# A change to a kernel

A Trainium2 kernel in Tile for eight cores. Each change is traced through the code before it is run; then its result is given, and at the end why.

## The inputs

From the reference program:

~~~python
kernel_name = 'mk_conv_preact_d2_conv_nhwc128_61e03d'
~~~

The reference program's inputs, by name, type and shape, before any split over the cores:

~~~text
x: bfloat16 [32, 56, 56, 128]
L0_conv_rpb_table: bfloat16 [169, 4]
L0_conv_w_qkv: bfloat16 [384, 128]
L0_conv_w_proj: bfloat16 [128, 128]
L0_conv_b_proj: bfloat16 [128]
L1_conv_w0: bfloat16 [128, 128, 32]
L1_conv_w1: bfloat16 [128, 128, 32]
L1_conv_W1: bfloat16 [128, 512]
L1_conv_b1: bfloat16 [512]
L1_conv_W2: bfloat16 [512, 128]
L1_conv_b2: bfloat16 [128]
~~~

## The kernel

This version passes the check below.

~~~python
import numpy as np
import ml_dtypes
from concourse import bass, mybir, libnrt
from concourse.libnrt import PhysicalAddress
BF = mybir.dt.bfloat16
F32 = mybir.dt.float32
ET = mybir.EngineType
ACT = mybir.ActivationFunctionType
ALU = mybir.AluOpType
AX = mybir.AxisListType
NIMG = 4
NM = 32
GROUPS = [list(range(8))]
def input_shard_spec():
    return {"x": (("core_a", "core_b", "hbm"), None, None, None)}
def _consts():
    bf = ml_dtypes.bfloat16
    parts = {}
    parts["ident"] = np.eye(128, dtype=np.float32)
    j2 = np.zeros((128, 128), np.float32)
    for j in range(49):
        j2[48 - j, j] = 1.0
        j2[48 - j, 64 + j] = 1.0
    parts["flip"] = j2
    n = np.arange(56)
    D = np.sqrt(2.0 / 56) * np.cos(np.pi * (2 * n[:, None] + 1) * np.arange(NM)[None, :] / 112.0)
    D[:, 0] = np.sqrt(1.0 / 56)
    R = D[(n + 3) % 56]
    fh = np.zeros((128, 64), np.float32)
    for a in range(2):
        fh[a * 56:(a + 1) * 56, a * NM:(a + 1) * NM] = R
    parts["fwd"] = fh
    valid = np.zeros((128, 1), np.float32)
    valid[0:49] = valid[64:113] = 1.0
    parts["valid"] = np.repeat(valid, 16, 1)
    reg = np.array([1, 1, 1, 1, 2, 2, 2])
    ii, jj = np.meshgrid(np.arange(7), np.arange(7), indexing="ij")
    ii, jj = ii.reshape(-1), jj.reshape(-1)
    def m(bottom, right):
        r = (reg[ii] if bottom else 0 * ii) * 10 + (reg[jj] if right else 0 * jj)
        return (r[:, None] == r[None, :]).astype(np.float32)
    mask = np.zeros((128, 2, 4, 49), np.float32)
    for v in range(2):
        for p in range(4):
            mask[0:49, v, p] = m(False, v == 1)
            mask[64:113, v, p] = m(p == 3, v == 1)
    parts["mask"] = mask.reshape(128, -1)
    ch = np.zeros((4, NM, 4, 56), np.float32)
    for a in range(4):
        ch[a, :, a, :] = R.T
    parts["invh"] = ch.reshape(128, 224)
    cw = np.zeros((4, NM, 7, 4, 2, 4), np.float32)
    for b in range(7):
        for j in range(4):
            for half in range(2):
                for r in range(4):
                    cw[r, :, b, j, half, r] = R[half * 28 + 4 * b + j]
    parts["invw"] = cw.reshape(128, 7 * 32)
    where, off = {}, 0
    for k, v in parts.items():
        where[k] = (off, v.shape[1])
        off += v.shape[1]
    table = np.concatenate(list(parts.values()), 1).astype(bf)
    g = np.kron(np.eye(32), np.ones((4, 4))) / (4.0 * 3136.0)
    return table, where, g.astype(np.float32)
def _rolled(x, j0=0, j1=28):
    lead = (slice(None),) * (len(x.shape) - 3)
    for p0, r0, nr in ((0, 3, 53), (53, 0, 3)):
        for half, lo, hi, w0 in ((0, 0, 28, 3), (1, 0, 25, 31), (1, 25, 28, -25)):
            lo, hi = max(lo, j0), min(hi, j1)
            if lo < hi:
                yield slice(half * 56 + p0, half * 56 + p0 + nr), slice(lo, hi), x[lead + (slice(r0, r0 + nr), slice(w0 + lo, w0 + hi), slice(None))]
def kernel(tc, ins, outs):
    nc = tc.nc
    x, out = ins["x"], outs[0]
    land = [nc.dram_tensor(f"land{i}", [8, 112, 28 * 128], BF) for i in range(NIMG)]
    scr = [nc.dram_tensor(f"scr{i}", [2, 56, 28, 128], BF) for i in range(NIMG)]
    table, where, gmat = _consts()
    ctab = nc.inline_tensor(table, name="c_table")
    cgind = nc.inline_tensor(gmat, name="c_gind")
    consts = tc.sbuf_pool(name="consts", bufs=1)
    keep = consts.__enter__()
    pool1 = tc.sbuf_pool(name="p1", bufs=1)
    sb = pool1.__enter__()
    psum1 = tc.psum_pool(name="ps1", bufs=1)
    ps = psum1.__enter__()
    xs = [keep.tile([112, 28, 128], BF, name=f"x_{i}") for i in range(NIMG)]
    def load_x(i, engines):
        for k, (p_, t_, src) in enumerate(_rolled(x[i])):
            engines[k % len(engines)].dma_start(out=xs[i][p_, t_, :], in_=src)
    load_x(0, [nc.sync, nc.scalar])
    ones = keep.tile([112, 1], BF, name="ones")
    nc.vector.memset(ones[:], 1.0)
    mhalf = keep.tile([128, 1], F32, name="mhalf")
    nc.vector.memset(mhalf[:], -0.5)
    tbl = keep.tile([128, table.shape[1]], BF, name="tbl")
    cut = where["valid"][0] + 16
    nc.scalar.dma_start(out=tbl[:, 0:cut], in_=ctab[:, 0:cut])
    wraw = sb.tile([128, 3, 128], BF, name="wraw")
    nc.sync.dma_start(out=wraw[:], in_=ins["L0_conv_w_qkv"][:].rearrange("(t d) c -> d t c", t=3))
    gind = keep.tile([128, 128], F32, name="gind")
    nc.scalar.dma_start(out=gind[:], in_=cgind[:])
    wpraw = sb.tile([128, 128], BF, name="wpraw")
    nc.sync.dma_start(out=wpraw[:], in_=ins["L0_conv_w_proj"][:])
    tab = keep.tile([49, 7, 28], BF, name="tab")
    for a in range(7):
        src = bass.AP(tensor=ins["L0_conv_rpb_table"], offset=a * 13 * 4, ap=[[4, 7], [52, 7], [1, 28]])
        (nc.sync if a % 2 else nc.scalar).dma_start(out=tab[a * 7:(a + 1) * 7, :, :], in_=src)
    nc.sync.dma_start(out=tbl[:, cut:], in_=ctab[:, cut:])
    def part(name):
        o, n = where[name]
        return tbl[:, o:o + n]
    ident, flip, valid = part("ident"), part("flip"), part("valid")
    fwd, invh, invw = part("fwd")[0:112], part("invh"), part("invw")
    mask = part("mask").rearrange("p (v q i) -> p v q i", v=2, q=4)
    load_x(1, [nc.sync])
    brow = keep.tile([112, 2, 128], BF, name="brow")
    for k, key in enumerate(("L0_conv_b_proj", "L1_conv_b2")):
        nc.sync.dma_start(out=brow[:, k, :], in_=bass.AP(tensor=ins[key], offset=0, ap=[[0, 112], [1, 128]]))
    colr = keep.tile([128, 5], BF, name="colr")
    nc.sync.dma_start(out=colr[:, 0:4], in_=ins["L1_conv_b1"][:].rearrange("(k p) -> p k", p=128))
    nc.sync.dma_start(out=colr[:, 4:5], in_=ins["L0_conv_b_proj"][:].rearrange("(p k) -> p k", k=1))
    w1 = keep.tile([128, 512], BF, name="w1")
    nc.sync.dma_start(out=w1[:], in_=ins["L1_conv_W1"][:])
    w2 = keep.tile([128, 4, 128], BF, name="w2")
    nc.sync.dma_start(out=w2[:], in_=ins["L1_conv_W2"][:].rearrange("(k p) o -> p k o", p=128))
    wm = [keep.tile([128, NM, 128], BF, name=f"wm{k}") for k in range(2)]
    rall = keep.tile([128, NIMG * 8 * 16], F32, name="rall")
    cols = keep.tile([128, 5], F32, name="cols")
    b1 = cols[:, 0:4]
    bsum = keep.tile([112, 128], F32, name="bsum")
    crow = [keep.tile([112, 128], F32, name=f"crow{i}") for i in range(NIMG)]
    ccol = [keep.tile([128, 2], F32, name=f"ccol{i}") for i in range(NIMG)]
    def fourier_tiles(pool, k):
        d = {"x1w": pool.tile([112, 28, 128], BF, name=f"x1w{k}")}
        d["F"] = [pool.tile([128, NM, 56], BF, name=f"F{k}{a}") for a in range(2)]
        d["YT"] = pool.tile([128, 2, 56, NM], BF, name=f"YT{k}")
        d["Y"] = pool.tile([128, 2, 14, 128], BF, name=f"Y{k}")
        return d
    sets = [fourier_tiles(keep, 0)]
    mraw = keep.tile([128, 128, NM], BF, name="mraw")
    NV, NP = 4, 2
    vts = [sb.tile([128, 4, 4, 33], BF, name=f"vt{k}") for k in range(NV)]
    p2s = [sb.tile([128, 16, 128], BF, name=f"pbd{k}") for k in range(NP)]
    xTs = [sb.tile([128, 64, 64], BF, name=f"xT{k}") for k in range(2)]
    kTs = [sb.tile([128, 4 * 392 + 16], BF, name=f"kT{k}") for k in range(3)]
    qms = [sb.tile([128, 4, 4 * 392], BF, name=f"qm{k}") for k in range(2)]
    nc.vector.memset(xTs[0][:, :, 49:64], 0.0)
    for k in range(2):
        nc.gpsimd.memset(qms[k][:].rearrange("p h t -> p (h t)").bitcast(F32), 0.0)
    for k in range(3):
        nc.gpsimd.memset(kTs[k][:, 1568:1584], 0.0)
    for k in range(NP):
        nc.gpsimd.memset(p2s[k][:].rearrange("p g t -> p (g t)").bitcast(F32), 0.0)
        nc.gpsimd.memset(p2s[k][0:64, :, 49:64], 1.0)
        nc.gpsimd.memset(p2s[k][64:128, :, 113:128], 1.0)
    nc.gpsimd.memset(xTs[1][:, :, 49:64], 0.0)
    def gram(gp, xt, j0, j1):
        for j in range(j0, j1):
            nc.tensor.matmul(gp[:, 0:128], lhsT=xt[:, j, :], rhs=xt[:, j, :], start=(j == 0), stop=(j == 27), skip_group_check=True)
            nc.tensor.matmul(gp[:, 128:129], lhsT=xt[:, j, :], rhs=ones[:], start=False, stop=(j == 27), skip_group_check=True)
    class Stats:
        def __init__(self, pool, ps, bufs, shift=None):
            self.pool, self.ps, self.bufs, self.shift = pool, ps, bufs, shift
        def start(self):
            self.gp = self.ps.tile([128, 130], F32, name="g", tag="m", bufs=self.bufs)
        def sums(self):
            pool, gp = self.pool, self.gp
            junk = pool.tile([128, 128], F32, name="junk", bufs=1)
            st = pool.tile([128, 2], F32, name="st", bufs=2)
            nc.vector.tensor_tensor(junk[:], gp[:, 0:128], ident, ALU.mult)
            nc.vector.tensor_copy(st[:, 1:2], gp[:, 128:129])
            nc.vector.tensor_reduce(st[:, 0:1], junk[:], AX.X, ALU.add)
            if self.shift is not None:
                c, nc_ = self.shift
                u = pool.tile([128, 1], F32, name="shu", bufs=2)
                nc.vector.scalar_tensor_tensor(u[:], in0=st[:, 1:2], scalar=2.0, in1=nc_, op0=ALU.mult, op1=ALU.add)
                nc.vector.tensor_tensor(st[:, 1:2], st[:, 1:2], nc_, ALU.add)
                nc.vector.scalar_tensor_tensor(st[:, 0:1], in0=u[:], scalar=c, in1=st[:, 0:1], op0=ALU.mult, op1=ALU.add)
            self.st = st
        def average(self):
            self.mp = self.ps.tile([128, 2], F32, name="mp", tag="m", bufs=self.bufs)
            nc.tensor.matmul(self.mp[:], lhsT=gind[:], rhs=self.st[:], start=True, stop=True)
        def root(self):
            pool = self.pool
            mv = pool.tile([128, 2], F32, name="mv", bufs=2)
            r = pool.tile([128, 1], F32, name="r", bufs=2)
            var = pool.tile([128, 1], F32, name="var", bufs=2)
            nc.vector.tensor_copy(mv[:], self.mp[:])
            nc.vector.tensor_tensor(var[:], mv[:, 1:2], mv[:, 1:2], ALU.mult)
            nc.vector.tensor_tensor(var[:], mv[:, 0:1], var[:], ALU.subtract)
            nc.vector.tensor_scalar(var[:], var[:], 0.0, 1e-5, ALU.max, ALU.add)
            nc.gpsimd.tensor_tensor(r[:], var[:], mhalf[:], ALU.pow)
            self.r, self.mv = r, mv
    wT = sb.tile([128, 384], BF, name="wT")
    wpT = sb.tile([128, 128], BF, name="wpT")
    ebt = sb.tile([128, 2, 4, 4, 49], BF, name="ebt")
    img = [dict() for _ in range(NIMG)]
    fimg = [dict() for _ in range(NIMG)]
    def setup_weights():
        tp = ps.tile([128, 512], BF, name="wtp", tag="m", bufs=4)
        for t in range(3):
            nc.tensor.transpose(tp[:, t * 128:(t + 1) * 128], wraw[:, t, :], ident)
        nc.tensor.transpose(tp[:, 384:512], wpraw[:], ident)
        nc.vector.tensor_copy(wT[:], tp[:, 0:384])
        nc.vector.tensor_copy(wpT[:], tp[:, 384:512])
    def setup_bias():
        bp = ps.tile([128, 196], F32, name="bp", tag="m", bufs=4)
        nc.tensor.matmul(bp[:], lhsT=flip[0:49], rhs=tab[:].rearrange("p a b -> p (a b)"), start=True, stop=True)
        eb = sb.tile([128, 4, 49], BF, name="eb")
        nc.scalar.activation(eb[:], bp[:].rearrange("p (i h) -> p h i", h=4), ACT.Exp)
        for v in range(2):
            for p in range(4):
                nc.vector.tensor_tensor(ebt[:, v, p], eb[:], mask[:, v, p].unsqueeze(1).broadcast_to([128, 4, 49]), ALU.mult)
        for k in range(NV):
            nc.vector.tensor_copy(vts[k][:].rearrange("p q h e -> p (q h) e")[:, :, 32], valid)
    def gram_part(i, j0, j1):
        d = img[i]
        if j0 == 0:
            d["stats"] = Stats(sb, ps, 4)
            d["stats"].start()
        gram(d["stats"].gp, xs[i], j0, j1)
    def weights_a(i):
        d = img[i]
        d["stats"].root()
    def weights_b(i):
        d = img[i]
        r, mv = d["stats"].r, d["stats"].mv
        ws = sb.tile([128, 384], BF, name="ws", bufs=2)
        nmu = sb.tile([128, 1], BF, name="nmu", bufs=2)
        nc.vector.tensor_scalar(nmu[:], mv[:, 1:2], -1.0, None, ALU.mult)
        nc.vector.tensor_scalar(ws[:, 0:128], wT[:, 0:128], r[:], 32.0 ** -0.5, ALU.mult, ALU.mult)
        nc.vector.tensor_scalar(ws[:, 128:384], wT[:, 128:384], r[:], None, ALU.mult)
        d["ws"], d["nmu"] = ws, nmu
    def weights_c(i):
        d = img[i]
        ws, nmu = d["ws"], d["nmu"]
        bq = ps.tile([128, 2], F32, name="bq", tag="m", bufs=4)
        nc.tensor.matmul(bq[:, 0:1], lhsT=ws[:, 0:128], rhs=nmu[:], start=True, stop=True)
        nc.tensor.matmul(bq[:, 1:2], lhsT=ws[:, 256:384], rhs=nmu[:], start=True, stop=True)
        bqv = sb.tile([128, 1], F32, name="bqv", bufs=2)
        nc.vector.tensor_copy(bqv[:], bq[:, 0:1])
        vb = sb.tile([128, 112], BF, name="vb", bufs=2)
        nc.vector.tensor_copy(vb[:], bq[:, 1:2].broadcast_to([128, 112]))
        d["bq"], d["vb"] = bqv, vb
    def constants(i):
        vb = img[i]["vb"]
        cp = ps.tile([128, 129], F32, name="cp", tag="m", bufs=4)
        nc.tensor.matmul(cp[0:112, 0:128], lhsT=vb[:], rhs=wpT[:], start=True, stop=True, skip_group_check=True)
        nc.tensor.matmul(cp[:, 128:129], lhsT=wpT[:], rhs=vb[:, 0:1], start=True, stop=True, skip_group_check=True)
        nc.vector.tensor_tensor(crow[i][:], cp[0:112, 0:128], bsum[:], ALU.add)
        nc.vector.tensor_tensor(ccol[i][:, 0:1], cp[:, 128:129], cols[:, 4:5], ALU.add)
        nc.vector.tensor_scalar(ccol[i][:, 1:2], ccol[i][:, 0:1], 3136.0, None, ALU.mult)
    def xT_part(i, q):
        tp = ps.tile([128, 7, 2, 56], BF, name="xtp", tag="m", bufs=4)
        for j in range(7):
            nc.tensor.transpose(tp[:, j].rearrange("p a b -> p (a b)"), xs[i][:, q * 7 + j, :], ident[0:112, 0:112])
        xT = xTs[i % 2]
        for a in range(2):
            s = 2 * q + a
            dst = xT[:, s * 8:s * 8 + 8, 0:49].rearrange("p w (i j) -> p w i j", j=7)
            src = tp[:, :, a].rearrange("p j (w i) -> p w i j", i=7)
            if a:
                nc.vector.tensor_copy(dst, src)
            else:
                nc.scalar.copy(dst, src)
    def qk(i, s, direct=False):
        d = img[i]
        hf = 2 * i + s // 4
        if s % 4 == 0 and not direct:
            d["qT"] = sb.tile([128, 1568], BF, name="qT", bufs=2)
        kT, qm, ws = kTs[hf % 3], qms[hf % 2], d["ws"]
        c0 = (s % 4) * 392
        rhs = xTs[i % 2][:, s * 8:s * 8 + 8, 0:49]
        qp = ps.tile([128, 392], F32, name="qp", tag="m", bufs=4)
        nc.tensor.matmul(qp[:], lhsT=ws[:, 0:128], rhs=rhs, start=True, stop=True)
        if direct:
            for h in range(4):
                b = slice(32 * h, 32 * h + 32)
                if h < 2:
                    nc.scalar.activation(qm[b, h, c0:c0 + 392], qp[b], ACT.Identity, bias=d["bq"][b])
                else:
                    nc.vector.tensor_scalar(qm[b, h, c0:c0 + 392], qp[b], d["bq"][b], None, ALU.add)
        else:
            nc.scalar.activation(d["qT"][:, c0:c0 + 392], qp[:], ACT.Identity, bias=d["bq"][:])
        kp = ps.tile([128, 392], F32, name="kp", tag="m", bufs=4)
        nc.tensor.matmul(kp[:], lhsT=ws[:, 128:256], rhs=rhs, start=True, stop=True)
        nc.vector.tensor_copy(kT[:, c0:c0 + 392], kp[:])
        if s % 4 == 3 and not direct:
            for h in range(4):
                nc.sync.dma_start(out=qm[32 * h:32 * h + 32, h, :], in_=d["qT"][32 * h:32 * h + 32, :])
    def vee(u):
        i, s = divmod(u, 8)
        vt = vts[u % NV]
        vp = ps.tile([128, 4, 128], F32, name="vp", tag="m", bufs=4)
        for p in range(4):
            w = s * 8 + 2 * p
            nc.tensor.matmul(vp[:, p, :], lhsT=xTs[i % 2][:, w:w + 2, :].rearrange("c w t -> c (w t)"), rhs=img[i]["ws"][:, 256:384], start=True, stop=True)
        nc.scalar.copy(vt[:].rearrange("p q h e -> p (q h) e")[:, :, 0:32], vp[:].rearrange("p q (h e) -> p (q h) e", e=32))
    st = {}
    def scores(u):
        i, s = divmod(u, 8)
        hf = u // 4
        sp = ps.tile([128, 2, 512], F32, name="sp", tag="s", bufs=1)
        for p in range(4):
            for ab in range(2):
                c = ((s % 4) * 8 + 2 * p + ab) * 49
                nc.tensor.matmul(sp[64 * ab:64 * ab + 64, p // 2, (p % 2) * 196:(p % 2) * 196 + 196],
                                 lhsT=kTs[hf % 3][:, c:c + 64], rhs=qms[hf % 2][:, :, c:c + 49], start=True, stop=True)
        pe = sb.tile([128, 16, 49], BF, name="pe", bufs=2)
        nc.scalar.activation(pe[:].rearrange("p (b g) t -> p b (g t)", b=2), sp[:, :, 0:392], ACT.Exp)
        st["pe", u] = pe
    def mult(u):
        pe = st.pop(("pe", u))
        ebv = ebt[:, 1 if u % 8 == 7 else 0].rearrange("p q h t -> p (q h) t")
        p2 = p2s[u % NP]
        nc.gpsimd.tensor_tensor(p2[0:64, :, 0:49], pe[0:64], ebv[0:64], ALU.mult)
        nc.vector.tensor_tensor(p2[64:128, :, 64:113], pe[64:128], ebv[64:128], ALU.mult)
    def attend(u):
        p2, vt = p2s[u % NP], vts[u % NV]
        op = ps.tile([128, 2, 512], F32, name="op", tag="o", bufs=1)
        for p in range(4):
            for h in range(4):
                c = (p % 2) * 132 + h * 33
                nc.tensor.matmul(op[:, p // 2, c:c + 33], lhsT=p2[:, p * 4 + h, :], rhs=vt[:, p, h, :], start=True, stop=True)
        ov = op[:, :, 0:264].rearrange("p b (g e) -> p b g e", e=33)
        rr = rall[:, u * 16:u * 16 + 16].rearrange("p (b g) -> p b g", b=2)
        nc.vector.reciprocal(rr, ov[:, :, :, 32])
        ob = sb.tile([128, 2, 8, 32], BF, name="ob", bufs=2)
        nc.vector.tensor_tensor(ob[:], ov[:, :, :, 0:32], rr.unsqueeze(3).broadcast_to([128, 2, 8, 32]), ALU.mult)
        st["ob", u] = ob
    def oT_part(u):
        i, s = divmod(u, 8)
        d = img[i]
        if s == 0:
            d["oT"] = sb.tile([128, 28, 2, 56], BF, name="oT", bufs=2)
        ob = st.pop(("ob", u))
        tp = ps.tile([128, 4, 128], BF, name="otp", tag="m", bufs=4)
        for p in range(4):
            nc.tensor.transpose(tp[:, p, :], ob[:].rearrange("p b g e -> p (b g e)")[:, p * 128:(p + 1) * 128], ident)
        src = tp[:].rearrange("c p (a t) -> c (p a) t", a=2)[:, :, 0:49].rearrange("c w (i j) -> c j w i", j=7)
        q = s // 2
        dst = d["oT"][:, 7 * q:7 * q + 7, s % 2, :].rearrange("c j (w i) -> c j w i", i=7)
        nc.scalar.copy(dst, src)
    def proj(i, b):
        d = img[i]
        pp = ps.tile([112, 4, 128], F32, name="pp", tag="m", bufs=4)
        for j in range(4):
            nc.tensor.matmul(pp[:, j, :], lhsT=d["oT"][:, 4 * b + j].rearrange("c a h -> c (a h)"), rhs=wpT[:], start=True, stop=True)
        nc.vector.tensor_tensor(xs[i][:, 4 * b:4 * b + 4, :], pp[:], xs[i][:, 4 * b:4 * b + 4, :], ALU.add)
        if b == 6:
            nc.sync.dma_start(out=scr[i][:].rearrange("a h j c -> (a h) (j c)"), in_=xs[i][:].rearrange("p j c -> p (j c)"))
    def load_w(i):
        d = fimg[i]
        d.update(sets[i % 2])
        for a in range(2):
            for half in range(2):
                p0 = a * 56 + half * 28
                nc.sync.dma_start(out=d["x1w"][p0:p0 + 28, :, :], in_=scr[i][half, a::2].rearrange("n j c -> j n c"))
        d["src"] = (d["x1w"], xs[i])
    def dct(ps, bufs, i, a, b):
        n = 8 if b < 3 else 4
        d = fimg[i]
        F, src = d["F"][a], d["src"][a]
        fp = ps.tile([128, 16, NM], F32, name="fp", tag="m", bufs=bufs)
        for k in range(n):
            nc.tensor.matmul(fp[:, 2 * k:2 * k + 2, :].rearrange("c a m -> c (a m)"), lhsT=src[:, 8 * b + k, :], rhs=fwd, start=True, stop=True)
        dst = F[:, :, 16 * b:16 * b + 2 * n].rearrange("c m t -> c t m")
        if b % 2:
            nc.vector.tensor_scalar(dst, fp[:, 0:2 * n, :], d["stats"].r[:], None, ALU.mult)
        else:
            nc.scalar.activation(dst, fp[:, 0:2 * n, :], ACT.Identity, scale=d["stats"].r[:])
        if b == 3:
            nc.vector.tensor_scalar(F[:, 0, :], F[:, 0, :], d["dc"][:], None, ALU.add)
    def mix(ps, bufs, i, a, b):
        d = fimg[i]
        mp = ps.tile([128, 8, 56], F32, name="mix", tag="m", bufs=bufs)
        for k in range(8):
            nc.tensor.matmul(mp[:, k, :], lhsT=wm[a][:, 8 * b + k, :], rhs=d["F"][a][:, 8 * b + k, :], start=True, stop=True)
        dst = d["YT"][:, a, :, 8 * b:8 * b + 8].rearrange("o t m -> o m t")
        if b % 2:
            nc.vector.tensor_copy(dst, mp[:])
        else:
            nc.scalar.copy(dst, mp[:])
    def flipY(ps, bufs, i, a, b):
        d = fimg[i]
        tp = ps.tile([128, 7, 128], BF, name="ytp", tag="m", bufs=bufs)
        yf = d["YT"][:, a].rearrange("o t m -> o (t m)")
        for k in range(7):
            g = 7 * b + k
            nc.tensor.transpose(tp[:, k, :], yf[:, g * 128:(g + 1) * 128], ident)
        if b % 2:
            nc.vector.tensor_copy(d["Y"][:, a, 7 * b:7 * b + 7, :], tp[:])
        else:
            nc.scalar.copy(d["Y"][:, a, 7 * b:7 * b + 7, :], tp[:])
    def dc(pool, i):
        d = fimg[i]
        r, mv = d["stats"].r, d["stats"].mv
        d["dc"] = pool.tile([128, 1], F32, name="dc", bufs=2)
        nc.vector.tensor_tensor(d["dc"][:], ccol[i][:, 0:1], mv[:, 1:2], ALU.subtract)
        nc.vector.tensor_scalar(d["dc"][:], d["dc"][:], r[:], 56.0 ** 0.5, ALU.mult, ALU.mult)
    def prologue(pool, ps, bufs, i):
        d = fimg[i]
        d["stats"] = S = Stats(pool, ps, bufs, (ccol[i][:, 0:1], ccol[i][:, 1:2]))
        def first():
            S.start()
            gram(S.gp, xs[i], 0, 14)
        yield first
        yield lambda: gram(S.gp, xs[i], 14, 28)
        yield S.sums
        yield S.average
        yield S.root
        yield lambda: dc(pool, i)
        for a in (1, 0):
            for b in range(4):
                yield lambda a=a, b=b: dct(ps, bufs, i, a, b)
        yield lambda: nc.gpsimd.tensor_tensor(xs[i][:], xs[i][:], crow[i][:].unsqueeze(1).broadcast_to([112, 28, 128]), ALU.add)
        for a in (1, 0):
            for b in range(4):
                yield lambda a=a, b=b: mix(ps, bufs, i, a, b)
        for a in (1, 0):
            for b in range(2):
                yield lambda a=a, b=b: flipY(ps, bufs, i, a, b)
    eng = {ET.PE, ET.Activation, ET.DVE, ET.Pool}
    NU = NIMG * 8
    PROJ = {5: (0,), 7: (1,), 8: (2,), 9: (3,), 10: (4,), 11: (5, 6)}
    with tc.manual_schedule(engines=eng):
        gram_part(0, 0, 28)
        setup_weights()
        img[0]["stats"].sums()
        xT_part(0, 0)
        img[0]["stats"].average()
        weights_a(0)
        xT_part(0, 1)
        weights_b(0)
        setup_bias()
        weights_c(0)
        for s in range(4):
            qk(0, s, direct=True)
        xT_part(0, 2)
        xT_part(0, 3)
        vee(0)
        scores(0)
        load_x(2, [nc.sync])
        qk(0, 4)
        late = []
        for t in range(NU + 4):
            i, k = divmod(t, 8)
            nx = i + 1
            if 0 <= t - 2 < NU:
                attend(t - 2)
            if 0 <= t - 1 < NU:
                mult(t - 1)
            if t + 1 < NU:
                vee(t + 1)
            if t == 0:
                gram_part(1, 0, 28)
            if nx < NIMG:
                if k == 0:
                    img[nx]["stats"].sums()
                if k == 1:
                    img[nx]["stats"].average()
                    weights_a(nx)
                if k == 2:
                    weights_b(nx)
                    xT_part(nx, 0)
                if k == 3:
                    weights_c(nx)
                if 3 <= k < 6:
                    xT_part(nx, k - 2)
            if t == 2:
                constants(0)
            if nx < NIMG and k == 6:
                constants(nx)
            if t > 0 and t + 5 < NU + 1 and t + 4 < NU:
                qk(*divmod(t + 4, 8))
            if nx + 1 < NIMG and k >= 4:
                gram_part(nx + 1, 7 * (k - 4), 7 * (k - 3))
            for pi in (i - 1, i):
                if 0 <= pi < NIMG:
                    for b in PROJ.get(t - 8 * pi, ()):
                        proj(pi, b)
            if 0 <= t - 3 < NU:
                oT_part(t - 3)
            if 0 < t < NU:
                scores(t)
            for _ in range((len(late) + NU + 3 - t) // (NU + 4 - t)):
                late.pop(0)()
            if t == 0:
                nc.vector.tensor_copy(cols[:], colr[:])
                nc.vector.tensor_tensor(bsum[:], brow[:, 0, :], brow[:, 1, :], ALU.add)
            if t == 3:
                load_x(3, [nc.sync])
            if t in (4, 13):
                nc.sync.dma_start(out=mraw[:], in_=ins[f"L1_conv_w{t // 13}"][:])
            if t in range(6, 12) or t in range(15, 21):
                w, o = (0, t - 6) if t < 14 else (1, t - 15)
                o0, o1 = o * 128 // 6 // 2 * 2, (o + 1) * 128 // 6 // 2 * 2
                nc.gpsimd.tensor_copy(wm[w][:, :, o0:o1], mraw[:, o0:o1, :].rearrange("i o m -> i m o"))
            if t == 21:
                load_w(0)
            if t == 25:
                late = list(prologue(sb, ps, 4, 0))
    psum1.__exit__(None, None, None)
    pool1.__exit__(None, None, None)
    CUTS = [(28,)] * (NIMG - 1) + [(8, 16, 24, 28)]
    with (
        tc.sbuf_pool(name="p2", bufs=1) as sb,
        tc.psum_pool(name="ps2", bufs=1) as ps,
        tc.collective(replica_groups=GROUPS, shared_outs=[t[:] for t in land], sems=sum(len(c) for c in CUTS)) as cc,
    ):
        sets.append(fourier_tiles(sb, 1))
        sem = list(cc.sems)
        def idct(i, b):
            Y = fimg[i]["Y"]
            ip = ps.tile([128, 448], F32, name="ip", tag="i", bufs=1)
            for g in range(2):
                nc.tensor.matmul(ip[:, g * 224:(g + 1) * 224], lhsT=Y[:, 1, 2 * b + g, :], rhs=invh, start=(g == 0), stop=False, skip_group_check=True)
            for g in range(14):
                o_ = ip[:].rearrange("o (j a h) -> o j a h", j=4, a=2)[:, :, :, 4 * g:4 * g + 4]
                nc.tensor.matmul(o_, lhsT=Y[:, 0, g, :], rhs=invw[:, 32 * b:32 * b + 32].rearrange("p (j a h) -> p j a h", j=4, a=2),
                                 start=False, stop=(g == 13), skip_group_check=True)
            hT = sb.tile([128, 448], BF, name="hT", bufs=2)
            nc.scalar.copy(hT[:], ip[:])
            fimg[i]["hT", b] = hT
        def ffn1(i, b):
            hT = fimg[i].pop(("hT", b))
            h1 = sb.tile([128, 4, 448], BF, name="h1", bufs=2)
            for k in range(4):
                fp = ps.tile([128, 448], F32, name="f1", tag="f", bufs=3)
                nc.tensor.matmul(fp[:], lhsT=w1[:, k * 128:(k + 1) * 128], rhs=hT[:], start=True, stop=True)
                if k % 2 == 0:
                    nc.scalar.activation(h1[:, k, :], fp[:], ACT.Relu, bias=b1[:, k:k + 1])
                else:
                    nc.vector.tensor_scalar(h1[:, k, :], fp[:], b1[:, k:k + 1], 0.0, ALU.add, ALU.max)
            fimg[i]["h1", b] = h1
        def ffn2(i, b):
            h1 = fimg[i].pop(("h1", b))
            if b == 0:
                fimg[i]["ot"] = sb.tile([112, 28, 128], BF, name="ot", bufs=2)
            op = ps.tile([112, 4, 128], F32, name="f2", tag="f2", bufs=1)
            for j in range(4):
                for k in range(4):
                    nc.tensor.matmul(op[:, j, :], lhsT=h1[:, k, j * 112:(j + 1) * 112], rhs=w2[:, k, :], start=(k == 0), stop=(k == 3), skip_group_check=True)
            nc.vector.tensor_tensor(fimg[i]["ot"][:, 4 * b:4 * b + 4, :], op[:], xs[i][:, 4 * b:4 * b + 4, :], ALU.add)
        with tc.manual_schedule(engines={ET.PE, ET.Activation, ET.DVE}):
            idct(0, 0)
            for i in range(NIMG):
                fill = []
                if i + 1 < NIMG:
                    load_w(i + 1)
                    fill = list(prologue(sb, ps, 3, i + 1))
                n = len(fill)
                j0 = 0
                for b in range(7):
                    part_ = fill[n * b // 7:n * (b + 1) // 7]
                    m = len(part_)
                    ffn1(i, b)
                    for f in part_[:m // 2]:
                        f()
                    if b + 1 < 7:
                        idct(i, b + 1)
                    elif i + 1 < NIMG:
                        pass
                    for f in part_[m // 2:]:
                        f()
                    ffn2(i, b)
                    if 4 * b + 4 in CUTS[i]:
                        if b == 6 and i + 1 < NIMG:
                            idct(i + 1, 0)
                        _gather(tc, cc, i, sem.pop(0), fimg[i]["ot"], land[i], out, j0, 4 * b + 4)
                        j0 = 4 * b + 4
    consts.__exit__(None, None, None)
def _gather(tc, cc, i, sem, ot, land, out, j0, j1):
    nc = tc.nc
    for arm in tc.SwitchCoreId([ET.Pool]):
        rank = arm.logical % 8
        root = arm.logical - rank
        phys = lambda l: libnrt.logical_to_physical_core_id(l, arm.node_id_4, trn_type="TRN2")
        dphys = phys(root)
        dpa = PhysicalAddress.from_phys(dphys, node_id=arm.node_id_4)
        if rank:
            mask = libnrt.get_dma_mask_from_physical(arm.pa.phys % 128, dphys % 128)
            dst = land[rank].rearrange("p (j c) -> p j c", c=128)[:, j0:j1, :]
            cc.remote_dma(dst, ot[:, j0:j1, :], remote_sem=sem, pid=dpa.pnc, routing_id=dpa.rid, dma_engine_mask=mask)
        else:
            total = sum(bin(libnrt.get_dma_mask_from_physical(phys(root + r) % 128, dphys % 128)).count("1") for r in range(1, 8))
            cc.wait_entry_barrier(synchronizes=[land[:]])
            cc.wait_inc(sem, total, acquire=[land[:]])
    lv = land[:].rearrange("r p (j c) -> r p j c", c=128)
    for arm in tc.SwitchCoreId([ET.SP]):
        if arm.logical % 8 == 0:
            for ps, ts, dst in _rolled(out[i], j0, j1):
                nc.sync.dma_start(out=dst, in_=ot[ps, ts, :])
            for ps, ts, dst in _rolled(out[4 + i::4], j0, j1):
                nc.sync.dma_start(out=dst, in_=lv[1:, ps, ts, :])
~~~

## The check

Each version is built for the chip and then run in the instruction-level simulator with its race detector on. The run must end, and the outputs must be finite and agree with the reference within bounds. A version can fail by a data race, a semaphore race, a deadlock, NaN or inf, wrong values, a read of memory that it has not written, or a refusal by the build. The simulator fills memory that was never written with NaN and refuses most reads of bytes that still belong to an earlier tile. Tile gives a tile its slot at its first write; tiles of one tag take their slots in the order in which the code first writes them, while other ready work may be reordered; a deadlock over slots is found when the kernel is built. The race detector takes semaphore waits and drains, with what follows from them, as order. Queue order serves between TensorE's matmuls and transposes, except in the row-tile case below; on another engine it does not order a compute instruction's write after an earlier compute instruction's read, whatever the distance. It also counts as data races, when nothing orders them, two engines on one PSUM bank and 32-partition quadrant, reads included; two matmuls from different row tiles of one tiling mode into one bank and quadrant; and two Pool instructions in which different Q7 cores both read or both write the same 16 partitions, the cores being counted from each operand's start partition. A wait on an engine's compute instruction covers its earlier compute instructions. Most reads of SBUF or PSUM bytes last written under another tensor's name are refused, padding included.

## Change 1, to the kernel above

~~~diff
--- before.py
+++ after.py
@@ -178,9 +178,11 @@
                 nc.vector.tensor_tensor(st[:, 1:2], st[:, 1:2], nc_, ALU.add)
                 nc.vector.scalar_tensor_tensor(st[:, 0:1], in0=u[:], scalar=c, in1=st[:, 0:1], op0=ALU.mult, op1=ALU.add)
             self.st = st
+            busy(dve=600)
         def average(self):
             self.mp = self.ps.tile([128, 2], F32, name="mp", tag="m", bufs=self.bufs)
             nc.tensor.matmul(self.mp[:], lhsT=gind[:], rhs=self.st[:], start=True, stop=True)
+            busy(dve=400)
         def root(self):
             pool = self.pool
             mv = pool.tile([128, 2], F32, name="mv", bufs=2)
@@ -192,6 +194,33 @@
             nc.vector.tensor_scalar(var[:], var[:], 0.0, 1e-5, ALU.max, ALU.add)
             nc.gpsimd.tensor_tensor(r[:], var[:], mhalf[:], ALU.pow)
             self.r, self.mv = r, mv
+    load = {"act": 0, "dve": 0}
+    def slot():
+        m = max(load.values())
+        for k in load:
+            load[k] = max(load[k], m - 700) - m
+    def busy(act=0, dve=0):
+        load["act"] += act
+        load["dve"] += dve
+    def evac(dst, src, bias=None, scale=None, relu=False, cost=(0, 0)):
+        if load["act"] + cost[0] <= load["dve"] + cost[1]:
+            load["act"] += cost[0]
+            if bias is None and scale is None:
+                nc.scalar.copy(dst, src)
+            elif scale is not None:
+                nc.scalar.activation(dst, src, ACT.Identity, scale=scale)
+            else:
+                nc.scalar.activation(dst, src, ACT.Relu if relu else ACT.Identity, bias=bias)
+        else:
+            load["dve"] += cost[1]
+            if bias is None and scale is None:
+                nc.vector.tensor_copy(dst, src)
+            elif scale is not None:
+                nc.vector.tensor_scalar(dst, src, scale, None, ALU.mult)
+            elif relu:
+                nc.vector.tensor_scalar(dst, src, bias, 0.0, ALU.add, ALU.max)
+            else:
+                nc.vector.tensor_scalar(dst, src, bias, None, ALU.add)
     wT = sb.tile([128, 384], BF, name="wT")
     wpT = sb.tile([128, 128], BF, name="wpT")
     ebt = sb.tile([128, 2, 4, 4, 49], BF, name="ebt")
@@ -202,18 +231,18 @@
         for t in range(3):
             nc.tensor.transpose(tp[:, t * 128:(t + 1) * 128], wraw[:, t, :], ident)
         nc.tensor.transpose(tp[:, 384:512], wpraw[:], ident)
-        nc.vector.tensor_copy(wT[:], tp[:, 0:384])
-        nc.vector.tensor_copy(wpT[:], tp[:, 384:512])
+        nc.scalar.copy(wT[:], tp[:, 0:384])
+        nc.scalar.copy(wpT[:], tp[:, 384:512])
     def setup_bias():
         bp = ps.tile([128, 196], F32, name="bp", tag="m", bufs=4)
         nc.tensor.matmul(bp[:], lhsT=flip[0:49], rhs=tab[:].rearrange("p a b -> p (a b)"), start=True, stop=True)
-        eb = sb.tile([128, 4, 49], BF, name="eb")
         nc.scalar.activation(eb[:], bp[:].rearrange("p (i h) -> p h i", h=4), ACT.Exp)
-        for v in range(2):
-            for p in range(4):
-                nc.vector.tensor_tensor(ebt[:, v, p], eb[:], mask[:, v, p].unsqueeze(1).broadcast_to([128, 4, 49]), ALU.mult)
         for k in range(NV):
-            nc.vector.tensor_copy(vts[k][:].rearrange("p q h e -> p (q h) e")[:, :, 32], valid)
+            nc.gpsimd.tensor_copy(vts[k][:].rearrange("p q h e -> p (q h) e")[:, :, 32], valid)
+    eb = sb.tile([128, 4, 49], BF, name="eb")
+    def setup_mask(v):
+        for p in range(4):
+            nc.vector.tensor_tensor(ebt[:, v, p], eb[:], mask[:, v, p].unsqueeze(1).broadcast_to([128, 4, 49]), ALU.mult)
     def gram_part(i, j0, j1):
         d = img[i]
         if j0 == 0:
@@ -260,10 +289,7 @@
             s = 2 * q + a
             dst = xT[:, s * 8:s * 8 + 8, 0:49].rearrange("p w (i j) -> p w i j", j=7)
             src = tp[:, :, a].rearrange("p j (w i) -> p w i j", i=7)
-            if a:
-                nc.vector.tensor_copy(dst, src)
-            else:
-                nc.scalar.copy(dst, src)
+            evac(dst, src, cost=(378, 473))
     def qk(i, s, direct=False):
         d = img[i]
         hf = 2 * i + s // 4
@@ -274,21 +300,24 @@
         rhs = xTs[i % 2][:, s * 8:s * 8 + 8, 0:49]
         qp = ps.tile([128, 392], F32, name="qp", tag="m", bufs=4)
         nc.tensor.matmul(qp[:], lhsT=ws[:, 0:128], rhs=rhs, start=True, stop=True)
-        if direct:
-            for h in range(4):
-                b = slice(32 * h, 32 * h + 32)
-                if h < 2:
-                    nc.scalar.activation(qm[b, h, c0:c0 + 392], qp[b], ACT.Identity, bias=d["bq"][b])
-                else:
-                    nc.vector.tensor_scalar(qm[b, h, c0:c0 + 392], qp[b], d["bq"][b], None, ALU.add)
-        else:
-            nc.scalar.activation(d["qT"][:, c0:c0 + 392], qp[:], ACT.Identity, bias=d["bq"][:])
+        if not direct:
+            evac(d["qT"][:, c0:c0 + 392], qp[:], bias=d["bq"][:], cost=(471, 533))
         kp = ps.tile([128, 392], F32, name="kp", tag="m", bufs=4)
         nc.tensor.matmul(kp[:], lhsT=ws[:, 128:256], rhs=rhs, start=True, stop=True)
-        nc.vector.tensor_copy(kT[:, c0:c0 + 392], kp[:])
+        if not direct:
+            evac(kT[:, c0:c0 + 392], kp[:], cost=(378, 473))
+        else:
+            d["direct"] = (kT, qm, c0, qp, kp)
         if s % 4 == 3 and not direct:
             for h in range(4):
                 nc.sync.dma_start(out=qm[32 * h:32 * h + 32, h, :], in_=d["qT"][32 * h:32 * h + 32, :])
+    def qk_evac():
+        d = img[0]
+        kT, qm, c0, qp, kp = d.pop("direct")
+        for h in range(4):
+            b = slice(32 * h, 32 * h + 32)
+            evac(qm[b, h, c0:c0 + 392], qp[b], bias=d["bq"][b], cost=(471, 533))
+        evac(kT[:, c0:c0 + 392], kp[:], cost=(378, 473))
     def vee(u):
         i, s = divmod(u, 8)
         vt = vts[u % NV]
@@ -296,7 +325,7 @@
         for p in range(4):
             w = s * 8 + 2 * p
             nc.tensor.matmul(vp[:, p, :], lhsT=xTs[i % 2][:, w:w + 2, :].rearrange("c w t -> c (w t)"), rhs=img[i]["ws"][:, 256:384], start=True, stop=True)
-        nc.scalar.copy(vt[:].rearrange("p q h e -> p (q h) e")[:, :, 0:32], vp[:].rearrange("p q (h e) -> p (q h) e", e=32))
+        evac(vt[:].rearrange("p q h e -> p (q h) e")[:, :, 0:32], vp[:].rearrange("p q (h e) -> p (q h) e", e=32), cost=(478, 597))
     st = {}
     def scores(u):
         i, s = divmod(u, 8)
@@ -309,6 +338,7 @@
                                  lhsT=kTs[hf % 3][:, c:c + 64], rhs=qms[hf % 2][:, :, c:c + 49], start=True, stop=True)
         pe = sb.tile([128, 16, 49], BF, name="pe", bufs=2)
         nc.scalar.activation(pe[:].rearrange("p (b g) t -> p b (g t)", b=2), sp[:, :, 0:392], ACT.Exp)
+        busy(act=704)
         st["pe", u] = pe
     def mult(u):
         pe = st.pop(("pe", u))
@@ -316,6 +346,7 @@
         p2 = p2s[u % NP]
         nc.gpsimd.tensor_tensor(p2[0:64, :, 0:49], pe[0:64], ebv[0:64], ALU.mult)
         nc.vector.tensor_tensor(p2[64:128, :, 64:113], pe[64:128], ebv[64:128], ALU.mult)
+        busy(dve=477)
     def attend(u):
         p2, vt = p2s[u % NP], vts[u % NV]
         op = ps.tile([128, 2, 512], F32, name="op", tag="o", bufs=1)
@@ -328,6 +359,7 @@
         nc.vector.reciprocal(rr, ov[:, :, :, 32])
         ob = sb.tile([128, 2, 8, 32], BF, name="ob", bufs=2)
         nc.vector.tensor_tensor(ob[:], ov[:, :, :, 0:32], rr.unsqueeze(3).broadcast_to([128, 2, 8, 32]), ALU.mult)
+        busy(dve=770)
         st["ob", u] = ob
     def oT_part(u):
         i, s = divmod(u, 8)
@@ -341,13 +373,14 @@
         src = tp[:].rearrange("c p (a t) -> c (p a) t", a=2)[:, :, 0:49].rearrange("c w (i j) -> c j w i", j=7)
         q = s // 2
         dst = d["oT"][:, 7 * q:7 * q + 7, s % 2, :].rearrange("c j (w i) -> c j w i", i=7)
-        nc.scalar.copy(dst, src)
+        evac(dst, src, cost=(378, 473))
     def proj(i, b):
         d = img[i]
         pp = ps.tile([112, 4, 128], F32, name="pp", tag="m", bufs=4)
         for j in range(4):
             nc.tensor.matmul(pp[:, j, :], lhsT=d["oT"][:, 4 * b + j].rearrange("c a h -> c (a h)"), rhs=wpT[:], start=True, stop=True)
         nc.vector.tensor_tensor(xs[i][:, 4 * b:4 * b + 4, :], pp[:], xs[i][:, 4 * b:4 * b + 4, :], ALU.add)
+        busy(dve=602)
         if b == 6:
             nc.sync.dma_start(out=scr[i][:].rearrange("a h j c -> (a h) (j c)"), in_=xs[i][:].rearrange("p j c -> p (j c)"))
     def load_w(i):
@@ -366,10 +399,7 @@
         for k in range(n):
             nc.tensor.matmul(fp[:, 2 * k:2 * k + 2, :].rearrange("c a m -> c (a m)"), lhsT=src[:, 8 * b + k, :], rhs=fwd, start=True, stop=True)
         dst = F[:, :, 16 * b:16 * b + 2 * n].rearrange("c m t -> c t m")
-        if b % 2:
-            nc.vector.tensor_scalar(dst, fp[:, 0:2 * n, :], d["stats"].r[:], None, ALU.mult)
-        else:
-            nc.scalar.activation(dst, fp[:, 0:2 * n, :], ACT.Identity, scale=d["stats"].r[:])
+        evac(dst, fp[:, 0:2 * n, :], scale=d["stats"].r[:], cost=(150 + 53 * n, 130 + 67 * n))
         if b == 3:
             nc.vector.tensor_scalar(F[:, 0, :], F[:, 0, :], d["dc"][:], None, ALU.add)
     def mix(ps, bufs, i, a, b):
@@ -378,10 +408,7 @@
         for k in range(8):
             nc.tensor.matmul(mp[:, k, :], lhsT=wm[a][:, 8 * b + k, :], rhs=d["F"][a][:, 8 * b + k, :], start=True, stop=True)
         dst = d["YT"][:, a, :, 8 * b:8 * b + 8].rearrange("o t m -> o m t")
-        if b % 2:
-            nc.vector.tensor_copy(dst, mp[:])
-        else:
-            nc.scalar.copy(dst, mp[:])
+        evac(dst, mp[:], cost=(424, 531))
     def flipY(ps, bufs, i, a, b):
         d = fimg[i]
         tp = ps.tile([128, 7, 128], BF, name="ytp", tag="m", bufs=bufs)
@@ -389,10 +416,7 @@
         for k in range(7):
             g = 7 * b + k
             nc.tensor.transpose(tp[:, k, :], yf[:, g * 128:(g + 1) * 128], ident)
-        if b % 2:
-            nc.vector.tensor_copy(d["Y"][:, a, 7 * b:7 * b + 7, :], tp[:])
-        else:
-            nc.scalar.copy(d["Y"][:, a, 7 * b:7 * b + 7, :], tp[:])
+        evac(d["Y"][:, a, 7 * b:7 * b + 7, :], tp[:], cost=(798, 531))
     def dc(pool, i):
         d = fimg[i]
         r, mv = d["stats"].r, d["stats"].mv
@@ -404,10 +428,9 @@
         d["stats"] = S = Stats(pool, ps, bufs, (ccol[i][:, 0:1], ccol[i][:, 1:2]))
         def first():
             S.start()
-            gram(S.gp, xs[i], 0, 14)
+            gram(S.gp, xs[i], 0, 28)
+            S.sums()
         yield first
-        yield lambda: gram(S.gp, xs[i], 14, 28)
-        yield S.sums
         yield S.average
         yield S.root
         yield lambda: dc(pool, i)
@@ -433,20 +456,23 @@
         weights_a(0)
         xT_part(0, 1)
         weights_b(0)
+        qk(0, 0, direct=True)
+        weights_c(0)
+        qk_evac()
+        vee(0)
+        scores(0)
         setup_bias()
-        weights_c(0)
-        for s in range(4):
-            qk(0, s, direct=True)
+        qk(0, 1, direct=True)
+        qk_evac()
+        setup_mask(0)
         xT_part(0, 2)
         xT_part(0, 3)
-        vee(0)
-        scores(0)
         load_x(2, [nc.sync])
-        qk(0, 4)
         late = []
         for t in range(NU + 4):
             i, k = divmod(t, 8)
             nx = i + 1
+            slot()
             if 0 <= t - 2 < NU:
                 attend(t - 2)
             if 0 <= t - 1 < NU:
@@ -472,8 +498,13 @@
                 constants(0)
             if nx < NIMG and k == 6:
                 constants(nx)
-            if t > 0 and t + 5 < NU + 1 and t + 4 < NU:
-                qk(*divmod(t + 4, 8))
+            if t < 2:
+                qk(0, t + 2, direct=True)
+                qk_evac()
+                qk(0, 2 * t + 4)
+                qk(0, 2 * t + 5)
+            elif t + 5 < NU and t > 2:
+                qk(*divmod(t + 5, 8))
             if nx + 1 < NIMG and k >= 4:
                 gram_part(nx + 1, 7 * (k - 4), 7 * (k - 3))
             for pi in (i - 1, i):
@@ -487,14 +518,15 @@
             for _ in range((len(late) + NU + 3 - t) // (NU + 4 - t)):
                 late.pop(0)()
             if t == 0:
+                setup_mask(1)
                 nc.vector.tensor_copy(cols[:], colr[:])
                 nc.vector.tensor_tensor(bsum[:], brow[:, 0, :], brow[:, 1, :], ALU.add)
-            if t == 3:
+            if t == 6:
                 load_x(3, [nc.sync])
-            if t in (4, 13):
-                nc.sync.dma_start(out=mraw[:], in_=ins[f"L1_conv_w{t // 13}"][:])
-            if t in range(6, 12) or t in range(15, 21):
-                w, o = (0, t - 6) if t < 14 else (1, t - 15)
+            if t in (3, 11):
+                nc.sync.dma_start(out=mraw[:], in_=ins[f"L1_conv_w{t // 11}"][:])
+            if t in range(5, 11) or t in range(13, 19):
+                w, o = (0, t - 5) if t < 12 else (1, t - 13)
                 o0, o1 = o * 128 // 6 // 2 * 2, (o + 1) * 128 // 6 // 2 * 2
                 nc.gpsimd.tensor_copy(wm[w][:, :, o0:o1], mraw[:, o0:o1, :].rearrange("i o m -> i m o"))
             if t == 21:
@@ -511,9 +543,10 @@
     ):
         sets.append(fourier_tiles(sb, 1))
         sem = list(cc.sems)
+        NB = 8
         def idct(i, b):
             Y = fimg[i]["Y"]
-            ip = ps.tile([128, 448], F32, name="ip", tag="i", bufs=1)
+            ip = ps.tile([128, 448], F32, name="ip", tag="m", bufs=NB)
             for g in range(2):
                 nc.tensor.matmul(ip[:, g * 224:(g + 1) * 224], lhsT=Y[:, 1, 2 * b + g, :], rhs=invh, start=(g == 0), stop=False, skip_group_check=True)
             for g in range(14):
@@ -521,55 +554,53 @@
                 nc.tensor.matmul(o_, lhsT=Y[:, 0, g, :], rhs=invw[:, 32 * b:32 * b + 32].rearrange("p (j a h) -> p j a h", j=4, a=2),
                                  start=False, stop=(g == 13), skip_group_check=True)
             hT = sb.tile([128, 448], BF, name="hT", bufs=2)
-            nc.scalar.copy(hT[:], ip[:])
+            evac(hT[:], ip[:], cost=(424, 531))
             fimg[i]["hT", b] = hT
         def ffn1(i, b):
             hT = fimg[i].pop(("hT", b))
             h1 = sb.tile([128, 4, 448], BF, name="h1", bufs=2)
             for k in range(4):
-                fp = ps.tile([128, 448], F32, name="f1", tag="f", bufs=3)
+                fp = ps.tile([128, 448], F32, name="f1", tag="m", bufs=NB)
                 nc.tensor.matmul(fp[:], lhsT=w1[:, k * 128:(k + 1) * 128], rhs=hT[:], start=True, stop=True)
-                if k % 2 == 0:
-                    nc.scalar.activation(h1[:, k, :], fp[:], ACT.Relu, bias=b1[:, k:k + 1])
-                else:
-                    nc.vector.tensor_scalar(h1[:, k, :], fp[:], b1[:, k:k + 1], 0.0, ALU.add, ALU.max)
+                evac(h1[:, k, :], fp[:], bias=b1[:, k:k + 1], relu=True, cost=(518, 592))
             fimg[i]["h1", b] = h1
         def ffn2(i, b):
             h1 = fimg[i].pop(("h1", b))
             if b == 0:
                 fimg[i]["ot"] = sb.tile([112, 28, 128], BF, name="ot", bufs=2)
-            op = ps.tile([112, 4, 128], F32, name="f2", tag="f2", bufs=1)
+            op = ps.tile([112, 4, 128], F32, name="f2", tag="m", bufs=NB)
             for j in range(4):
                 for k in range(4):
                     nc.tensor.matmul(op[:, j, :], lhsT=h1[:, k, j * 112:(j + 1) * 112], rhs=w2[:, k, :], start=(k == 0), stop=(k == 3), skip_group_check=True)
             nc.vector.tensor_tensor(fimg[i]["ot"][:, 4 * b:4 * b + 4, :], op[:], xs[i][:, 4 * b:4 * b + 4, :], ALU.add)
+            busy(dve=602)
+        fill = []
+        sent = [0] * NIMG
         with tc.manual_schedule(engines={ET.PE, ET.Activation, ET.DVE}):
             idct(0, 0)
-            for i in range(NIMG):
-                fill = []
-                if i + 1 < NIMG:
+            for t in range(7 * NIMG + 1):
+                i, b = divmod(t, 7)
+                slot()
+                if b == 0 and i + 1 < NIMG:
                     load_w(i + 1)
-                    fill = list(prologue(sb, ps, 3, i + 1))
-                n = len(fill)
-                j0 = 0
-                for b in range(7):
-                    part_ = fill[n * b // 7:n * (b + 1) // 7]
-                    m = len(part_)
+                    fill = list(prologue(sb, ps, NB, i + 1))
+                n = -(-len(fill) // (7 - b))
+                now, fill = fill[:n], fill[n:]
+                if t < 7 * NIMG:
                     ffn1(i, b)
-                    for f in part_[:m // 2]:
-                        f()
-                    if b + 1 < 7:
-                        idct(i, b + 1)
-                    elif i + 1 < NIMG:
-                        pass
-                    for f in part_[m // 2:]:
-                        f()
-                    ffn2(i, b)
-                    if 4 * b + 4 in CUTS[i]:
-                        if b == 6 and i + 1 < NIMG:
-                            idct(i + 1, 0)
-                        _gather(tc, cc, i, sem.pop(0), fimg[i]["ot"], land[i], out, j0, 4 * b + 4)
-                        j0 = 4 * b + 4
+                for f in now[:n // 2]:
+                    f()
+                if t:
+                    ffn2(*divmod(t - 1, 7))
+                for f in now[n // 2:]:
+                    f()
+                if t + 1 < 7 * NIMG:
+                    idct(*divmod(t + 1, 7))
+                if t:
+                    pi, pb = divmod(t - 1, 7)
+                    if 4 * pb + 4 in CUTS[pi]:
+                        _gather(tc, cc, pi, sem.pop(0), fimg[pi]["ot"], land[pi], out, sent[pi], 4 * pb + 4)
+                        sent[pi] = 4 * pb + 4
     consts.__exit__(None, None, None)
 def _gather(tc, cc, i, sem, ot, land, out, j0, j1):
     nc = tc.nc
~~~

### Trace

1. The diff, hunk by hunk.
   - `Stats`: `busy(...)` bookkeeping only.
   - New `load`, `slot`, `busy`, `evac`: Python counters that pick ScalarE or VectorE for each evacuation.
   - `setup_weights`: the `wT` and `wpT` copies move to ScalarE.
   - `setup_bias`: the `vts` column-32 copies move to GpSimd. `eb` is allocated outside, and the mask products become `setup_mask(v)`, writing `ebt[:, v]`.
   - `xT_part`, `qk`, `vee`, `oT_part`, `dct`, `mix`, `flipY`: evacuated through `evac`. Direct `qk` defers its `qp`/`kp` evacuation to `qk_evac`.
   - `prologue`: the gram parts and `sums` are merged.
   - Opening order: `qk(0,0)`, `weights_c`, `qk_evac`, `vee(0)`, `scores(0)`, `setup_bias`, `qk(0,1)`, and so on.
   - Main loop: direct `qk(0,2)` and `qk(0,3)` at t=0,1, `qk(0,4..7)` there too, then `qk(t+5)`. `mraw` and `load_x(3)` trips are shifted.
   - Phase 2: one PSUM tag `m` with `NB = 8`, and a flat loop over t from 0 to 28 with `ffn2` one trip late.

2. Names and closures. `evac` and `busy` are called only after `load` exists, because `Stats` methods run inside the schedule. `eb` is assigned before `setup_bias()` is called. `d["bq"]` is set by `weights_c(0)` before the first `qk_evac()`. Nothing is undefined.

3. Operand legality. GpSimd now copies `valid` (SBUF, in `tbl`) to `vts[k]` (SBUF), so no PSUM operand is involved; the Trainium skill's PSUM page bars GpSimd only from PSUM. `evac` writes SBUF from PSUM on ScalarE or VectorE with `[P,1]` scalars, and both engines may read PSUM. Both forms compute the same function: Relu with bias against add then max 0, and scale against multiply. Closed.

4. PSUM slots in phase 1. Tag `m` has 4 banks, `s` has 2 and `o` has 2, which makes 8. In the opening the `m` tiles up to `bq` are g, wtp, xtp, mp, xtp, qp, kp, bq. `qp` and `kp` stay live across `bq`, so three are live; `qk_evac` then needs only `bqv`, copied from `bq`. The older tiles are drained by evacuations already issued. For `qk(0,1)`, `qp` and `kp` are evacuated at once. No cycle.

5. PSUM in phase 2. The only tag is `m` with 8 buffers. `ip` and `f1` are 448 x 4 = 1792 bytes, and `f2` is 512 x 4 = 2048, so each fits one bank and the total is 8 banks. Each tile is evacuated right after its matmuls, except g and `mp`, whose readers follow within the prologue. No cycle appears.

6. Phase 2 trips.
   - t=0: `idct(0,0)` has already run; `ffn1(0,0)`, then `idct(0,1)`.
   - t=6: b=6, so n = len(fill) and all of the prologue is issued before `idct(1,0)`, which reads `Y` of image 1.
   - t=7: `ffn2(0,6)`, then the gather of image 0.
   - t=28: `fill` is empty, n=0, only `ffn2(3,6)` and the last gather.
   - `h1` has 2 buffers: t and t-1 are live. `hT` has 2: `idct(t+1)` follows `ffn1(t)`.
   - `sem.pop(0)` is called in CUTS order, 7 in all. Closed.

7. `ebt` and `vts`. `setup_mask(0)` precedes `mult(0)` at t=1, and `setup_mask(1)` at t=0 precedes `mult(7)` at t=8. The column-32 writes precede `attend(0)` at t=2. The weight-mix staging reads `mraw` at t=5..10 before the second load at t=11, and Tile tracks that write after read. These close.

8. Is everything `scores(0)` reads written when it is moved ahead of `qk(0,1)`? The query side is `qms[0][:, :, c:c+49]`. The whole of `qms[k]` is zeroed by memset, and columns 0 to 391 of the diagonal blocks are filled by `qk_evac`. That side closes.

9. The key side is `lhsT=kTs[hf % 3][:, c:c + 64]` with `c = ((s % 4) * 8 + 2 * p + ab) * 49`. For u=0:
   - p=0, ab=0: c=0, columns 0 to 63.
   - p=1, ab=1: c=147, columns 147 to 210.
   - p=3, ab=0: c=294, columns 294 to 357.
   - p=3, ab=1: c=343, columns 343 to 406.

   The window is 64 wide although a window holds 49 keys, so the last one runs 15 columns past 392.

10. Who has written `kTs[0]` columns 392 to 406? `qk(0,0)` has c0 = 0 and its evacuation writes `kT[:, c0:c0 + 392]`, columns 0 to 391. The only other earlier writer is `nc.gpsimd.memset(kTs[k][:, 1568:1584], 0.0)`, which guards the end of the half and not the seam. Columns 392 to 783 come from `qk(0,1)`, now called after `scores(0)` and `setup_bias()`. Before the change all four direct `qk` calls came before `scores(0)`.

11. Could reordering save it? The PE is in `manual_schedule`, so the `scores(0)` matmul is issued before `qk(0,1)`'s key matmul. Tile's dependencies also follow code order, so the later write of columns 392 onward is held behind the earlier read. The read of never-written bytes happens on every schedule.

12. Do the stray columns matter? They produce partitions 113 to 127 of `sp` for p=3. `ACT.Exp` carries NaN into `pe[113:128]`. `mult` multiplies by the zero mask, and NaN times 0 stays NaN. `attend` contracts over all 128 partitions, so the zero `valid` rows do not remove it either. The values are not masked away.

13. Later seams. `scores(1)` reaches column 798 and `qk(0,2)` is issued at t=0. `scores(2)` reaches 1190 and `qk(0,3)` is issued at t=1. `scores(3)` ends at 1582, inside the memset tail. For the second half, `qk(0,4..7)` are done by t=1, ahead of `scores(4)`. Only unit 0 has the hole.

14. Weighing. Slots, PSUM banks, engine legality and the flat phase 2 loop hold. The certain fault is the first score tile reading `kTs[0]` columns 392 to 406 before any write, an uninitialised read that also shows as NaN further on. The forecast is a failure by a read of unwritten memory, with NaN as the other form in which the same fault could be reported.

Verdict before the run: it reads memory that it has not written, or goes out of bounds (chance of passing: 4 in 100).

### Result

The version read memory that it had not written, or went out of bounds.

~~~text
concourse.bass_interp.WorkerFailure: Worker process crashed during simulation: 1 (exit code 1), 2 (exit code 1), 3 (exit code 1), 4 (exit code 1), 5 (exit code 1), 6 (exit code 1), 7 (exit code 1), 8 (exit code 1)
Worker 1 raised RuntimeError: Attempt to read data for sbuf tensor kT0_177 (id: 48) accessed memory that's partially uninitialized
(The other workers' errors are in this exception's `raised`, and on stderr.)
~~~

## Trying a fix

Steps 9 and 10 found it: `kT0_177` in the message is `kTs[0]`, and "partially uninitialized" fits its columns 392 to 406 at `scores(0)`. A repair can give them finite values first; a memset does so and leaves `qk(0, 1, direct=True)` late, as the change wants.

~~~diff
--- before.py
+++ after.py
@@ -151,4 +151,5 @@
     for k in range(3):
         nc.gpsimd.memset(kTs[k][:, 1568:1584], 0.0)
+    nc.gpsimd.memset(kTs[0][:, 392:408], 0.0)
     for k in range(NP):
         nc.gpsimd.memset(p2s[k][:].rearrange("p g t -> p (g t)").bitcast(F32), 0.0)
~~~

The memset covers the whole overhang, so `scores(0)` reads only written bytes; the padding rows become finite and meet zero mask rows. Tile holds the evacuation of `qk(0, 1)` behind that read, and its real keys then replace the zeros before `scores(1)`. No slot or space is added. Later seams are filled in time. The remaining risk is a second fault, in the deferred evacuations or the flat second phase, that the crash hid; it looks small. Chance of passing: 88 in 100.

The patched version passed the check.

The run confirms that the zeros close the unwritten read and shows no second fault; the patched version was not run on a chip. The patch cures the fault: the overhang holds finite values, which the zero mask rows remove. It keeps the new opening and gives up little: one more Pool memset, which `scores(0)` must wait for. Calling `qk(0, 1, direct=True)` and its `qk_evac()` before `scores(0)` would be another place to mend.

## Why change 1 failed

The deciding rule is the check's own: a matmul's read of SBUF bytes that were never written is refused, whether or not a later mask would drop the result.

Before the change, four direct `qk` calls ran before `scores(0)` and filled columns 0 to 1567.

On a chip, finite stale bytes would mostly be masked away, but a NaN, or an exponential that overflows, times 0 is NaN. Whether harm would follow is unclear; it was not run.

The trace in hindsight. The forecast was right, and steps 9 and 10 decided it.

Step 5 is false in "except g and `mp`": inside `first`, `S.sums()` follows `gram(S.gp, xs[i], 0, 28)` at once, so only `mp` waits for a later prologue entry, `S.root`. The bank count of 8 stands.

The result settles step 14's doubt over the form: the read itself was refused. The patched version, with only the added memset, is consistent with what the trace closed on slots, PSUM tags, `ebt` and the flat second loop, though its pass tests no one of these alone.

To carry over. When a consumer is moved ahead of some of the producers of a shared tile, compare its full read window, padding included, with the columns written by then: here 64 columns were loaded for 49 keys, past the end of the first 392.
